# A change to a kernel

A Trainium2 kernel in raw Bass. Each change is traced through the code before it is run; then its result is given, and at the end why.

## The inputs

From the reference program:

~~~python
kernel_name = 'mk_flamingo_gated_d2_seqx_r8_d25e2c'
~~~

The reference program's inputs, by name, type and shape:

~~~text
x: float32 [8, 128, 256]
ctx_2048: float32 [8, 128, 256]
g_xattn: float32 [2]
g_ffn: float32 [2]
L0_xattn_ssm_kernel: float32 [16, 256]
L0_xattn_D: float32 [16]
L0_ffn_w_gate: float32 [256, 64]
L0_ffn_w_shared_up: float32 [256, 128]
L0_ffn_w_shared_down: float32 [64, 256]
L0_ffn_w_up: float32 [64, 256, 64]
L0_ffn_w_down: float32 [64, 32, 256]
L1_xattn_time_decay: float32 [256]
L1_xattn_time_first: float32 [256]
L1_ffn_gate_weight: float32 [8, 256]
L1_ffn_w_gate: float32 [8, 176, 256]
L1_ffn_w_up: float32 [8, 176, 256]
L1_ffn_w_down: float32 [8, 256, 176]
L1_ffn_w_shared_gate: float32 [352, 256]
L1_ffn_w_shared_up: float32 [352, 256]
L1_ffn_w_shared_down: float32 [256, 352]
~~~

## The kernel

This version passes the check below. Parts that the changes do not touch are left out, as marked.

~~~python
from contextlib import ExitStack
import concourse.bass as bass
from concourse import mybir
F32 = mybir.dt.float32
F32R = mybir.dt.float32r
BF16 = mybir.dt.bfloat16
U32 = mybir.dt.uint32
I32 = mybir.dt.int32
ALU = mybir.AluOpType
ACT = mybir.ActivationFunctionType
AX = mybir.AxisListType
P = 128
B, R, C = 8, 128, 256
NT = C // P
HEADS, HD = 16, 8
HG = 4
NHG = HEADS // HG
KW = HD * HD
BLK = NT * HG
LN_EPS = 1e-5
CF = 352
KT = (CF + P - 1) // P
CP = KT * P
E0, H0, TOP0, CAP0, HS0 = 64, 32, 6, 128, 64
ES0 = E0 + HS0 // H0
CH0 = ES0 * H0 // CF
CE0 = CF // H0
UW0 = CH0 * 2 * CF
NK0 = CH0 * KT
E1, H1, TOP1, HS1 = 8, 176, 2, 352
ES1 = E1 + HS1 // H1
CH1 = ES1 * H1 // CF
CE1 = CF // H1
# ... lines 34 to 47 stand in the diff
PIECES0 = (1, 2, 4, 5)
SPLITS0 = (0, 1, 3, 4)
RT0, RT1 = 11, 11
WK = 10
PK = 2
Y0 = 4
# ... lines 54 to 57 left out
def build(nc, small_d, x, ctx_t, ctx_rev, conv_pad, w0, w1, out):
    es = ExitStack()
    with es:
        def sb(name, shape, dt=F32, stack=es):
            return stack.enter_context(nc.sbuf_tensor(name, shape, dt))
        def pb(name, shape):
            return es.enter_context(nc.psum_tensor(name, shape, F32))
        def sem(name):
            return es.enter_context(nc.semaphore(name))
        small = sb("small", [P, SMALL])
        db = small[:, S_D:S_D + HEADS]
        gates_sb = small[:, S_GATE:S_GATE + 4]
        td = small[:, S_TD:S_TD + NT]
        fs = small[:, S_FS:S_FS + NT]
        wg0 = small[:, S_WG0:S_WG1].rearrange("p (t e) -> p t e", t=NT)
# ... lines 73 to 80 stand in the diff
        iota0 = sb("iota0", [P, E0])
        nhalf = sb("nhalf", [P, B])
        gt = sb("gt", [P, 4])
        tdc = sb("tdc", [P, NT])
# ... lines 85 to 94 left out
        xn = sb("xn", [P, C])
        a_stage = ExitStack()
        anti = sb("anti", [P, P], stack=a_stage)
        bstq = sb("bstq", [P, B, 6], stack=a_stage)
        mvq = sb("mvq", [P, B, 2], stack=a_stage)
        veq = sb("veq", [P, B], stack=a_stage)
        rsq = sb("rsq", [P, B], stack=a_stage)
        iota_i = sb("iota_i", [P, E0], I32, stack=a_stage)
        tz = sb("tz", [P, 2, HG, 2 * P], stack=a_stage)
        z = sb("z", [P, NT, HG, B * KW], stack=a_stage)
        qt = sb("qt", [P, NT, B, R], stack=a_stage)
        prod = sb("prod", [P, 4, B * KW], stack=a_stage)
# ... lines 107 to 115 stand in the diff
        av = sb("av", [P, CF])
        hw = sb("hw", [P, 2, CP])
        hT_hi = sb("hT_hi", [P, 2, CP], F32R)
        hT_lo = sb("hT_lo", [P, 2, CP], F32R)
# ... lines 120 to 123 left out
        xn2 = sb("xn2", [P, C])
        yt = xn2[:, :].rearrange("p (t r) -> p t r", t=NT)
        eq = sb("eq", [P, TOP0, E0])
        xT = sb("xT", [P, NT, R])
        xT_hi = sb("xT_hi", [P, 2, NT, R], F32R)
# ... lines 129 to 144 left out
        ve2 = sb("ve2", [P, 1])
        rs2 = sb("rs2", [P, 1])
        U = [pb(f"U{i}", [P, 2, 512]) for i in range(2)]
        HT = [pb(f"HT{i}", [P, 512]) for i in range(2)]
# ... lines 149 to 155 stand in the diff
        def up0(low, t, a, b):
            return (w0_hi, w0_lo)[low][:, t * UW0 + a:t * UW0 + b]
        def up1(low, t, a, b):
            return (w1u_hi, w1u_lo)[low][:, t * UW1 + a:t * UW1 + b]
        def down0(low, k):
            return (w0_hi, w0_lo)[low][:, NT * UW0 + k * C:NT * UW0 + (k + 1) * C]
        def down1_at(k):
            return (k // DPR) * UW0 + (k % DPR) * C
        def down1(low, k):
            return (w0_hi, w0_lo)[low][:, down1_at(k):down1_at(k) + C]
# ... lines 166 to 173 stand in the diff
        s0_hi, s0_lo = sem("s0_hi"), sem("s0_lo")
# ... lines 175 to 181 stand in the diff
        ln_step, var_ok, rstd_ok, xn_ok = sem("ln_step"), sem("var_ok"), sem("rstd_ok"), sem("xn_ok")
        xT_ps, xT_ok, xT_hi_ok, xT_lo_ok = sem("xT_ps"), sem("xT_ok"), sem("xT_hi_ok"), sem("xT_lo_ok")
        lg_ps, nmx_ok, exp_ok, route, mask_ok = sem("lg_ps"), sem("nmx_ok"), sem("exp_ok"), sem("route"), sem("mask_ok")
        pos_ps, g_ok, run_ok = sem("pos_ps"), sem("g_ok"), sem("run_ok")
        up_ps, sil_ok, av_ok, hw_ok = sem("up_ps"), sem("sil_ok"), sem("av_ok"), sem("hw_ok")
        hT_ps, hT_hi_ok, hT_lo_ok, down_ps = sem("hT_ps"), sem("hT_hi_ok"), sem("hT_lo_ok"), sem("down_ps")
        x2_ok, x4_ok, pad_ok, hpad_ok = sem("x2_ok"), sem("x4_ok"), sem("pad_ok"), sem("hpad_ok")
        ln2_step, var2_ok, rstd2_ok, xn2_ok = sem("ln2_step"), sem("var2_ok"), sem("rstd2_ok"), sem("xn2_ok")
# ... lines 190 to 195 stand in the diff
            return t[:, bass.ds(b, 1)].rearrange("p o c -> p (o c)")
        def ctx_of(b):
            if isinstance(b, int):
                return ct[:, :, b, :]
            return ct[:, :, bass.ds(b, 1), :].rearrange("p t o r -> p t (o r)")
        @block.sync
        def _(sp):
# ... lines 203 to 241 stand in the diff
            sp.wait_ge(out_done, 16 * B)
        @block.gpsimd
        def _(pool):
            pool.memset(ident[:], 0.0).then_inc(memset_ok, 1)
            pool.memset(anti[:], 0.0).then_inc(memset_ok, 1)
            pool.memset(tri[:], 1.0).then_inc(memset_ok, 1)
            pool.memset(ones[:], 1.0).then_inc(const_ok, 1)
            pool.memset(nhalf[:], -0.5).then_inc(const_ok, 1)
            pool.iota(iota_i[:], [[1, E0]], base=0, channel_multiplier=0).then_inc(iota_ok, 1)
            pool.wait_ge(memset_ok, 3)
            pool.affine_select(out=ident[:], in_=ident[:], compare_op=ALU.not_equal, fill=1.0, base=0,
                               pattern=[[-1, P]], channel_multiplier=1).then_inc(const_ok, 1)
            pool.affine_select(out=anti[:], in_=anti[:], compare_op=ALU.not_equal, fill=1.0, base=-(P - 1),
                               pattern=[[1, P]], channel_multiplier=1).then_inc(const_ok, 1)
# ... lines 256 to 285 stand in the diff
            def rstd2(b):
                pool.wait_ge(var2_ok, b + 1)
                pool.tensor_tensor(rs2[:], ve2[:], nhalf[:, 0:1], ALU.pow).then_inc(rstd2_ok, 1)
            def xT_low(n, par):
                pool.wait_ge(xT_hi_ok, n + 1)
                pool.tensor_tensor(xT_lo[:, par], xT[:], xT_hi[:, par].bitcast(F32), ALU.subtract)\
                    .then_inc(xT_lo_ok, 1)
            def weigh(q, par, weights, width):
                pool.wait_ge(av_ok, q + 1)
                if not (isinstance(q, int) and q < 2):
                    pool.wait_ge(hT_ps, q - 1)
                experts = CF // width
                pool.tensor_tensor(hw[:, par, 0:CF].rearrange("p (e h) -> p e h", e=experts),
                                   av[:].rearrange("p (e h) -> p e h", e=experts),
                                   weights.unsqueeze(2).to_broadcast([P, experts, width]), ALU.mult)\
                    .then_inc(hw_ok, 1)
            def weigh0(q, c, par):
# ... lines 303 to 312 stand in the diff
                pool.wait_ge(ek_ok, b + 1)
                pool.tensor_tensor(ev[:], ek[:], ctx_of(b), ALU.mult).then_inc(ev_ok, 1)
            def scaled_sum(b, s, count):
                pool.wait_ge(wk, WK * b + count)
                pool.tensor_tensor(s[:, :, 0:R], s[:, :, 0:R], c1[:].unsqueeze(2).to_broadcast([P, NT, R]),
                                   ALU.mult).then_inc(pk, 1)
            def divided(b):
                pool.wait_ge(kT_ps, b + 1)
                pool.sem_inc(passed_pool, 1)
                pool.tensor_copy(yt[:, :, 0:1], ctx_of(b)[:, :, 0:1]).then_inc(y_ok, 1)
                pool.wait_ge(wk, WK * b + WK)
                pool.tensor_tensor(yt[:, :, 1:R], ev[:, :, 1:R], ek[:, :, 1:R], ALU.mult).then_inc(y_ok, 1)
# ... lines 325 to 335 stand in the diff
                        if not first:
                            rstd2(b - 1)
                        rstd(b + 1)
# ... lines 339 to 342 left out
                    if k == CH0 - LAG:
# ... lines 344 to 346 left out
                    (weigh1 if last and c < LAG else weigh0)(q + k, c, tile_par)
                    if k == 2 and not first:
                        own_terms(b - 1)
# ... lines 350 to 367 stand in the diff
                    step0(2 * i + (k + 1), 1 - k, False, False)
            step0(B - 1, 1, False, True)
            def step1(b, par, first, last):
                q = CH1 * b + (Q1 + LAG)
                for k in range(CH1 if not last else CH1 - LAG):
# ... lines 373 to 382 left out
                    if k == CH1 - LAG:
                        pool.wait_ge(g_ok, b + (B + 2))
                    weigh1(q + k, (k + LAG) % CH1, par if k < CH1 - LAG else 1 - par)
                    if k == 1 and first:
                        own_terms(B - 1)
                    if first:
                        for m in DOWNS1[k]:
                            low_down1(m)
# ... lines 391 to 393 left out
            with pool.Fori(0, (B - 2) // 2) as i:
# ... lines 395 to 398 left out
        def _(act):
            act.wait_ge(small_in, 16)
            act.activation(gt[:], gates_sb, ACT.Tanh).then_inc(setup_act, 1)
# ... lines 402 to 405 left out
            act.activation(c1[:], umax[:], ACT.Exp, scale=-1.0).then_inc(setup_act, 1)
            act.activation(c2[:], umin[:], ACT.Exp).then_inc(setup_act, 1)
            for b in range(B):
# ... lines 409 to 424 stand in the diff
            def exp1(b):
                act.wait_ge(nmx_ok, b + 1)
                act.activation(es0[:, 0:E1], LG1, ACT.Exp, bias=nmx[:, 0:1]).then_inc(exp_ok, 1)
            def ek_of(b):
                act.wait_ge(kT_ps, b + 1)
                act.activation(ek[:].rearrange("p t r -> p (t r)"), TURN, ACT.Exp).then_inc(ek_ok, 1)
            def silu(q, par):
                act.wait_ge(up_ps, q + 1)
                if not (isinstance(q, int) and q == 0):
                    act.wait_ge(av_ok, q)
                act.activation(sil[:], U[par][:, 0, 0:CF], ACT.Silu).then_inc(sil_ok, 1)
            def high(q, par):
                act.wait_ge(hT_ps, q + 1)
# ... lines 438 to 464 stand in the diff
                        else:
                            exp0(b + 1)
                        if not first:
                            ek_of(b - 1)
            turned(0, 0)
            exp0(0)
# ... lines 471 to 478 stand in the diff
                    step0(2 * i + (k + 1), 1 - k, False, False)
            step0(B - 1, 1, False, True)
            def step1(b, par, first, last):
                q = CH1 * b + (Q1 + LAG)
                for k in range(CH1 if not last else CH1 - LAG):
                    upar = (CH1 * par + LAG + k) % 2
# ... lines 485 to 488 left out
                    if first:
                        for m in DOWNS1[k]:
                            split_down1(m)
# ... lines 492 to 500 left out
            with act.Fori(0, (B - 2) // 2) as i:
# ... lines 502 to 505 left out
        def _(pe):
            def turn(dst, src):
                return pe.transpose(dst, src, ident[:])
            pe.wait_ge(const_ok, 5)
            def q_turn(b):
                pe.wait_ge(qn_ok, b + 1)
                if b >= 4:
                    pe.wait_ge(qT_ok, b - 3)
# ... lines 514 to 554 stand in the diff
                    mm = pe.matmul(dst, xT[:, t, :], w[:, t, :], start=(t == 0), stop=(t == NT - 1))
                mm.then_inc(lg_ps, 1)
            def places(b):
                pe.wait_ge(mask_ok, b + 1)
                pe.wait_ge(run_ok, b + 1)
                pe.matmul(PS, tri[:], maskb[:], start=True, stop=False)
                pe.matmul(PS, ones[:], run[:], start=False, stop=True).then_inc(pos_ps, 1)
# ... lines 562 to 572 stand in the diff
                                       start=(i == 0), stop=(i == len(parts) - 1))
                mm.then_inc(up_ps, 1)
            def turn_h(q, par):
                pe.wait_ge(hw_ok, q + 1)
                if not (isinstance(q, int) and q < 2):
                    pe.wait_ge(hT_lo_ok, q - 1)
                for k in range(KT):
# ... lines 580 to 597 stand in the diff
            def yT(b):
                pe.wait_ge(y_ok, 2 * b + 2)
                for t in range(NT):
                    mm = turn(TURN[:, t * P:(t + 1) * P], yt[:, t, :])
                mm.then_inc(yT_ps, 1)
            def step0(b, par, first, last):
                q = CH0 * b + LAG
                for k in range(CH0):
                    c = (k + LAG) % CH0
                    if k < CH0 - LAG:
                        up(q + k, b, par, c, c % 2, up0)
                    elif last:
                        if c == 0:
                            pe.wait_ge(s1_lo, NU1)
# ... lines 612 to 617 left out
                    down(q + (k - LAG), (c + 1) % 2, k, CH0, down0, (x2_ok, b) if k == 0 and not first else None)
# ... lines 619 to 622 left out
                    if k == CH0 - LAG and not last:
                        places(b + 1)
                if not first:
# ... lines 626 to 632 stand in the diff
                    places(0)
            turn_h(0, 0)
            step0(0, 0, True, False)
            with pe.Fori(0, (B - 2) // 2) as i:
# ... lines 637 to 639 left out
            def step1(b, par, first, last):
                q = CH1 * b + (Q1 + LAG)
                for k in range(CH1 if not last else CH1 - LAG):
                    c, own = (k + LAG) % CH1, k < CH1 - LAG
                    upar = (CH1 * par + LAG + k) % 2
                    up(q + k, b + (B if own else B + 1), par if own else 1 - par, c, upar, up1)
# ... lines 646 to 648 left out
                    if first:
                        pe.wait_ge(s1_lo, NU1 + KT * (k + 1))
                    down(q + (k - LAG), 1 - upar, k, CH1, down1,
# ... lines 652 to 660 left out
            with pe.Fori(0, (B - 2) // 2) as i:
# ... lines 662 to 664 left out
            for c in range(CH1 - LAG, CH1):
                q = Q_END - CH1 + c
                if c < CH1 - 1:
                    turn_h(q + 1, (q + 1) % 2)
                down(q, q % 2, c, CH1, down1)
        @block.vector
        def _(dve):
# ... lines 672 to 681 left out
            dve.sem_inc(prod_ok, Y0)
            def z_of(hg, h):
                rows = cr[:, 0, :, bass.ds(hg * (HG * HD) + h * HD, HD)]
                dve.tensor_tensor(z[:, 0, h, :].rearrange("p (b i j) -> p b i j", b=B, i=HD),
                                  rows.unsqueeze(3).to_broadcast([P, B, HD, HD]),
                                  rows.unsqueeze(2).to_broadcast([P, B, HD, HD]), ALU.mult).then_inc(z_dve, 1)
            def tap_0(hg, h):
                block0 = dyn(tz[:, :, h, 0:P], hg % 2 if isinstance(hg, int) else hg & 1)
                dve.scalar_tensor_tensor(out=block0, in0=anti[:], scalar=db[:, bass.ds(hg * HG + h, 1)],
                                         in1=block0, op0=ALU.mult, op1=ALU.add).then_inc(toep_ok, 1)
# ... lines 692 to 701 stand in the diff
            dve.wait_ge(qstep, B)
            for b in range(B):
# ... lines 704 to 709 stand in the diff
                                  ALU.subtract, ALU.mult).then_inc(qn_ok, 1)
            dve.wait_ge(qT_ok, B)
            def sum_rows(hg, k):
                h, t = k // NT, k % NT
                dve.wait_ge(prod_ok, BLK * hg + (k + 1 + Y0))
                dve.tensor_reduce(oc[:, t, :, bass.ds(hg * (HG * HD) + h * HD, HD)],
                                  prod[:, k % 4, :].rearrange("p (b i j) -> p b j i", b=B, i=HD),
                                  AX.X, ALU.add).then_inc(oc_ok, 1)
            def step(hg, last):
                for k in range(BLK):
                    h, t = k // NT, k % NT
                    dve.wait_ge(conv_ps, BLK * hg + (k + 1))
                    if k >= 4:
                        dve.wait_ge(oc_ok, BLK * hg + (k - 3))
                    q = qt[:, t, :, bass.ds(hg * (HG * HD) + h * HD, HD)]
                    dve.tensor_tensor(prod[:, k % 4, :].rearrange("p (b i j) -> p b i j", b=B, i=HD),
                                      Y[k % Y0].rearrange("p (b i j) -> p b i j", b=B, i=HD),
                                      q.unsqueeze(3).to_broadcast([P, B, HD, HD]), ALU.mult)\
                        .then_inc(prod_ok, 1)
# ... lines 729 to 735 stand in the diff
                sum_rows(hg, BLK - 1)
                dve.wait_ge(oc_ok, BLK * (hg + 1))
            with dve.Fori(0, NHG - 1) as hg:
                step(hg, False)
            step(NHG - 1, True)
            def tile_of(b):
                return dyn(xs, b)
# ... lines 743 to 748 left out
            def normed(n, b):
                if not (isinstance(n, int) and n == 0):
                    dve.wait_ge(xT_ps, n)
                dve.wait_ge(rstd_ok, n + 1)
                dve.tensor_scalar(xn[:], tile_of(b), mv[:, 0:1], rs[:, 0:1], ALU.subtract, ALU.mult)\
# ... lines 754 to 760 stand in the diff
            stats(0, 0, x1_ok, 1)
            add_conv(1)
            add_conv(2)
# ... lines 764 to 770 left out
            dve.memset(hw[:, :, CF:CP], 0.0).then_inc(pad_ok, 1)
            dve.wait_ge(pad_ok, 4)
            def best(top, experts, at):
                after(dve.max(v8[:], sc[:, 0:experts]), route, at + 1)
                after(dve.max_index(i8[:], v8[:], sc[:, 0:experts]), route, at + 2)
                after(dve.tensor_copy(f8[:], i8[:]), route, at + 3)
                dve.tensor_tensor(eq[:, 0:top, 0:experts],
                                  iota0[:, 0:experts].unsqueeze(1).to_broadcast([P, top, experts]),
                                  f8[:, 0:top].unsqueeze(2).to_broadcast([P, top, experts]),
                                  ALU.is_equal).then_inc(route, 1)
            def chosen(top, experts, at):
                dve.wait_ge(route, at + 4)
                after(dve.tensor_reduce(mask[:, 0:experts], eq[:, 0:top, 0:experts].rearrange("p k e -> p e k"),
                                        AX.X, ALU.add), route, at + 5)
            def route0(b):
                at = RT0 * b
                dve.wait_ge(exp_ok, b + 1)
                after(dve.tensor_scalar(sc[:], es0[:], 1.0, None, ALU.add), route, at + 1)
                after(dve.reciprocal(sc[:], sc[:]), route, at + 2)
                best(TOP0, E0, at + 2)
# ... lines 791 to 793 left out
            def scores0(b):
                at = RT0 * b + 7
                dve.tensor_tensor(msc[:], mask[:], sc[:], ALU.mult).then_inc(route, 1)
                dve.tensor_reduce(den[:], v8[:, 0:TOP0], AX.X, ALU.add).then_inc(route, 1)
                dve.wait_ge(route, at + 2)
                dve.reciprocal(rden[:], den[:]).then_inc(route, 1)
            def weights0(b, par):
                at = RT0 * b + 10
                dve.wait_ge(pos_ps, b + 1)
                if not (isinstance(b, int) and b == 0):
                    dve.wait_ge(hw_ok, CH0 * b - CH0 + 1)
                dve.wait_ge(route, at)
                after(dve.scalar_tensor_tensor(out=g[:, par, 0:E0], in0=PS, scalar=float(CAP0), in1=msc[:],
                                               op0=ALU.is_lt, op1=ALU.mult), route, at + 1)
                dve.tensor_scalar(g[:, par, 0:E0], g[:, par, 0:E0], rden[:, 0:1], None, ALU.mult).then_inc(g_ok, 1)
# ... lines 809 to 812 left out
            def route1(b):
                at = RT1 * b + RT0 * B
                dve.wait_ge(exp_ok, b + (B + 1))
                after(dve.tensor_reduce(den[:], es0[:, 0:E1], AX.X, ALU.add), route, at + 1)
                after(dve.reciprocal(rden[:], den[:]), route, at + 2)
                after(dve.tensor_scalar(sc[:, 0:E1], es0[:, 0:E1], rden[:, 0:1], None, ALU.mult), route, at + 3)
                best(TOP1, E1, at + 3)
            def weights1(b, par):
                at = RT1 * b + RT0 * B
                chosen(TOP1, E1, at + 3)
                dve.tensor_tensor(msc[:, 0:E1], mask[:, 0:E1], sc[:, 0:E1], ALU.mult).then_inc(route, 1)
                dve.tensor_reduce(den[:], v8[:, 0:TOP1], AX.X, ALU.add).then_inc(route, 1)
                dve.wait_ge(route, at + 10)
                after(dve.reciprocal(rden[:], den[:]), route, at + 11)
                dve.tensor_scalar(g1[:, par, 0:E1], msc[:, 0:E1], rden[:, 0:1], None, ALU.mult).then_inc(g_ok, 1)
            def act_of(q, par):
                dve.wait_ge(sil_ok, q + 1)
                if not (isinstance(q, int) and q == 0):
                    dve.wait_ge(hw_ok, q)
                dve.tensor_tensor(av[:], sil[:], U[par][:, 1, 0:CF], ALU.mult).then_inc(av_ok, 1)
            def low(q, par):
                dve.wait_ge(hT_hi_ok, q + 1)
                dve.tensor_tensor(hT_lo[:, par], HT[par][:, 0:CP], hT_hi[:, par].bitcast(F32), ALU.subtract)\
                    .then_inc(hT_lo_ok, 1)
            def add(q, b, gate, done):
                dve.wait_ge(down_ps, q)
                dve.scalar_tensor_tensor(out=tile_of(b), in0=DN[:, 0:C], scalar=gt[:, gate:gate + 1],
                                         in1=tile_of(b), op0=ALU.mult, op1=ALU.add).then_inc(done, 1)
# ... lines 841 to 847 left out
            def normed2(b):
                dve.wait_ge(rstd2_ok, b + 1)
                dve.tensor_scalar(xn2[:], tile_of(b), mv2[:, 0:1], rs2[:, 0:1], ALU.subtract, ALU.mult)\
                    .then_inc(xn2_ok, 1)
            def scan(b, dst, src, ready):
                dve.wait_ge(*ready)
                for t in range(NT):
                    dve.tensor_tensor_scan(dst[:, t, 1:R + 1], dc[:, t:t + 1].to_broadcast([P, R]),
                                           src[:, t, :], 0.0, ALU.mult, ALU.add).then_inc(wk, 1)
            def with_own(b, own, s, count):
                dve.wait_ge(pk, PK * b + count)
                for t in range(NT):
                    dve.scalar_tensor_tensor(out=own[:, t, :], in0=own[:, t, :], scalar=c2[:, t:t + 1],
                                             in1=s[:, t, 0:R], op0=ALU.mult, op1=ALU.add).then_inc(wk, 1)
# ... lines 862 to 864 left out
            def add_y(b):
                dve.wait_ge(yT_ps, b + 1)
                dve.scalar_tensor_tensor(out=tile_of(b), in0=TURN, scalar=gt[:, 1:2],
                                         in1=tile_of(b), op0=ALU.mult, op1=ALU.add).then_inc(x3_ok, 1)
            def step0(b, par, first, last):
                q = CH0 * b + LAG
                def act(k):
                    act_of(q + k, (k + LAG) % 2)
                def low_of(k):
                    low(q + (k - 2), (k + LAG) % 2)
# ... lines 875 to 879 left out
                else:
                    stats(b + 1, b + 1, x1_ok, B)
# ... lines 882 to 929 left out
            low(0, 0)
            step0(0, 0, True, False)
            with dve.Fori(0, (B - 2) // 2) as i:
# ... lines 933 to 935 left out
            def step1(b, par, first, last):
                q = CH1 * b + (Q1 + LAG)
                last_b = B - 1
                def act(k):
                    act_of(q + k, (CH1 * par + LAG + k) % 2)
                def low_of(k):
                    low(q + (k - 2), (CH1 * par + LAG + k) % 2)
# ... lines 943 to 982 left out
            with dve.Fori(0, (B - 2) // 2) as i:
# ... lines 984 to 986 left out
_SHAPE = (B, R, C)
def kernel(x, ctx_2048, g_xattn, g_ffn, L0_xattn_ssm_kernel, L0_xattn_D, L0_ffn_w_gate, L0_ffn_w_shared_up,
# ... lines 989 to 997 left out
    def rows_first(a):
        return a.reshape(-1, P, C).transpose(1, 0, 2).reshape(P, -1)
    x = np.asarray(x)
    ctx = np.asarray(ctx_2048).transpose(2, 0, 1).reshape(NT, P, B, R)
    ctx_t = ctx.transpose(1, 0, 2, 3)
# ... lines 1003 to 1005 left out
    def gate_value(gate, value, chunks):
        both = np.stack([gate.reshape(C, chunks, CF), value.reshape(C, chunks, CF)], axis=2)
        return channels_first(both.reshape(C, -1))
    def padded_rows(w, chunks):
        w = np.concatenate([w.reshape(chunks, CF, C), np.zeros((chunks, CP - CF, C), f32)], axis=1)
        return rows_first(w)
    up0, sh0 = np.asarray(L0_ffn_w_up), np.asarray(L0_ffn_w_shared_up)
    w0 = np.concatenate([
        gate_value(np.concatenate([up0[:, :, :H0].transpose(1, 0, 2).reshape(C, -1), sh0[:, HS0:]], axis=1),
                   np.concatenate([up0[:, :, H0:].transpose(1, 0, 2).reshape(C, -1), sh0[:, :HS0]], axis=1), CH0),
        padded_rows(np.concatenate([np.asarray(L0_ffn_w_down).reshape(-1, C), np.asarray(L0_ffn_w_shared_down)]), CH0),
    ], axis=1)
    gate1 = np.concatenate([np.asarray(L1_ffn_w_gate).reshape(-1, C), np.asarray(L1_ffn_w_shared_gate)]).T
    value1 = np.concatenate([np.asarray(L1_ffn_w_up).reshape(-1, C), np.asarray(L1_ffn_w_shared_up)]).T
    down1 = np.concatenate([np.asarray(L1_ffn_w_down).transpose(0, 2, 1).reshape(-1, C),
                            np.asarray(L1_ffn_w_shared_down).T])
    w1 = np.concatenate([gate_value(gate1, value1, CH1), padded_rows(down1, CH1)], axis=1)
# ... lines 1023 to 1029 left out
    arrays = {"small": small, "x": x, "ctx_t": ctx_t, "ctx_rev": ctx_rev, "conv_pad": conv_pad, "w0": w0, "w1": w1}
# ... lines 1031 to 1037 left out
~~~

## The check

Each version is built for the chip and then run in the instruction-level simulator with its race detector on. The run must end, and the outputs must be finite and agree with the reference within bounds. A version can fail by a data race, a semaphore race, a deadlock, NaN or inf, wrong values, a read of memory that it has not written, or a refusal by the build. The simulator fills memory that was never written with NaN and refuses most reads of bytes that still belong to an earlier tile.

## Change 1, to the kernel above

~~~diff
--- before.py
+++ after.py
@@ -34,14 +34,20 @@
 UW1 = CH1 * 2 * CF
 NK1 = CH1 * KT
 Q1 = CH0 * B
-SL = 4
-PC0 = (NT * UW0 + NK0 * C) // (NHG * SL)
-PCU1 = NT * UW1 // (SL * B)
-NU1 = SL * B
-PCD1 = C
+L0 = 4
+W0 = NT * UW0 + NK0 * C
+NP0 = 16
+PC0 = W0 // NP0
+NPZ, NPL = 2, 3
+GR1 = 4
+NU1 = GR1 * B
+PCU1 = NT * UW1 // NU1
 ND1 = NK1
-DPR = (UW0 // 2) // C
+DPR = 3 * KT
+D1_OVER = -(-DPR * C // (2 * CF))
 DP0 = ND1 - 2 * KT
+DOWNS0 = [list(range(a, b)) for a, b in ((0, 0), (0, 0), (0, 2), (2, 4), (4, 6), (6, DP0))]
+Z0_POOL = (1, 2, 3)
 LAG = 3
 Q_END = Q1 + CH1 * B
 DOWNS1 = [list(range(DP0 + a, DP0 + b)) for a, b in ((0, 2), (2, 2), (2, 4), (4, ND1 - DP0), (0, 0))]
@@ -73,8 +79,10 @@
         wg1 = small[:, S_WG1:SMALL].rearrange("p (t e) -> p t e", t=NT)
         xs = sb("xs", [P, B, C])
         w0_hi = sb("w0_hi", [P, NT * UW0 + NK0 * C], F32R)
-        w0_lo = sb("w0_lo", [P, NT * UW0 + NK0 * C], F32R)
-        stage1 = sb("stage1", [P, SL, PCD1])
+        w0_in_place = ExitStack()
+        w0_raw = sb("w0_raw", [P, W0], stack=w0_in_place)
+        w0_in_place.close()
+        w0_lo = sb("w0_lo", [P, W0], F32R)
         ident = sb("ident", [P, P])
         tri = sb("tri", [P, P], BF16)
         ones = sb("ones", [P, P], BF16)
@@ -107,9 +115,11 @@
         oc = sb("oc", [P, NT, B, R], stack=a_stage)
         cr = sb("cr", [P, NT, B, R], stack=a_stage)
         qn = oc[:].rearrange("p t b r -> p (t b r)").rearrange("p (b c) -> p b c", b=B)
-        stage0 = sb("stage0", [P, SL, PC0], stack=a_stage)
         a_stage.close()
         w1u_hi = sb("w1u_hi", [P, NT * UW1], F32R)
+        w1_in_place = ExitStack()
+        w1_raw = sb("w1_raw", [P, NT * UW1], stack=w1_in_place)
+        w1_in_place.close()
         w1u_lo = sb("w1u_lo", [P, NT * UW1], F32R)
         ct = sb("ct", [P, NT, B, R])
         sil = sb("sil", [P, CF])
@@ -149,7 +159,7 @@
         DN = pb("DN", [P, 512])
         M0 = pb("M0", [P, 512])
         Y = [U[0][:, 0, :], U[0][:, 1, :], U[1][:, 0, :], U[1][:, 1, :]]
-        M = [M0, HT[0], HT[1], DN]
+        M = [M0, HT[0], HT[1], DN] + Y
         TURN, LG, PS = M0[:, 0:C], M0[:, C:C + E0], M0[:, C + E0:C + 2 * E0]
         g1 = g[:, :, E0 - E1:E0 - E1 + ES1]
         LG1 = M0[:, C:C + E1]
@@ -166,8 +176,9 @@
         ctx_in = [sem(f"ctx_in{i}") for i in range(NT)]
         x_in, small_in, ct_in, out_done = sem("x_in"), sem("small_in"), sem("ct_in"), sem("out_done")
         toep0_in, toep_in = sem("toep0_in"), sem("toep_in")
-        stage0_in = [sem(f"stage0_in{i}") for i in range(SL)]
-        stage1_in = [sem(f"stage1_in{i}") for i in range(SL)]
+        w0_in = [sem(f"w0_in{i}") for i in range(L0)]
+        w1_in = [sem(f"w1_in{i}") for i in range(L0)]
+        down1_in = [sem(f"down1_in{j}") for j in range(CH1)]
         memset_ok, const_ok, iota_ok = sem("memset_ok"), sem("const_ok"), sem("iota_ok")
         passed_dve, passed_pool = sem("passed_dve"), sem("passed_pool")
         setup_dve, setup_act = sem("setup_dve"), sem("setup_act")
@@ -175,7 +186,7 @@
         s1_hi, s1_lo = sem("s1_hi"), sem("s1_lo")
         qstep, qvar_ok, qrstd_ok, qn_ok = sem("qstep"), sem("qvar_ok"), sem("qrstd_ok"), sem("qn_ok")
         qT_ps, qT_ok = sem("qT_ps"), sem("qT_ok")
-        toep_ok, z_dve, z_pool = sem("toep_ok"), sem("z_dve"), sem("z_pool")
+        toep_ok, z_dve, z_pool, z0_pool = sem("toep_ok"), sem("z_dve"), sem("z_pool"), sem("z0_pool")
         conv_ps, oc_ok = sem("conv_ps"), sem("oc_ok")
         prod_ok = sem("prod_ok")
         oT_ps, x1_ok = sem("oT_ps"), sem("x1_ok")
@@ -190,6 +201,9 @@
         kT_ps, ek_ok, ev_ok, wk, pk = sem("kT_ps"), sem("ek_ok"), sem("ev_ok"), sem("wk"), sem("pk")
         y_ok, yT_ps, x3_ok = sem("y_ok"), sem("yT_ps"), sem("x3_ok")
         block = es.enter_context(nc.Block())
+        def z_dve_count(hg, h):
+            own = [i for i in range(HG) if i not in Z0_POOL]
+            return HG + len(own) * (hg - 1) + own.index(h) + 1 if hg else h + 1
         def dyn(t, b):
             if isinstance(b, int):
                 return t[:, b]
@@ -203,39 +217,30 @@
             def toeplitz(hg, signal):
                 src = bass.AP(conv_pad.tensor, hg * (HG * 3 * P), [[1, P], [3 * P, HG], [1, 2 * P]])
                 sp.dma_start(tz[:, hg % 2], src).then_inc(signal, 16)
-            def pieces0(grp):
-                for k in range(SL):
-                    if grp > 0:
-                        sp.wait_ge(s0_lo, SL * (grp - 1) + k + 1)
-                    at = (grp * SL + k) * PC0
-                    sp.dma_start(stage0[:, k, :], w0[:, at:at + PC0]).then_inc(stage0_in[k], 16)
             sp.dma_start(small[:], small_d).then_inc(small_in, 16)
             sp.dma_start(cr[:, 0], ctx_rev[:, 0]).then_inc(ctx_in[0], 16)
+            sp.dma_start(xs[:], x.rearrange("b r c -> r b c")).then_inc(x_in, 16)
             toeplitz(0, toep0_in)
             sp.dma_start(cr[:, 1], ctx_rev[:, 1]).then_inc(ctx_in[1], 16)
-            sp.dma_start(xs[:], x.rearrange("b r c -> r b c")).then_inc(x_in, 16)
             toeplitz(1, toep_in)
-            pieces0(0)
+            for i in range(L0):
+                part = slice(i * W0 // L0, (i + 1) * W0 // L0)
+                sp.dma_start(w0_raw[:, part], w0[:, part]).then_inc(w0_in[i], 16)
             for hg in range(2, NHG):
-                pieces0(hg - 1)
                 sp.wait_ge(toep_in, 16 * (hg - 1))
                 sp.wait_ge(conv_ps, BLK * (hg - 1))
                 toeplitz(hg, toep_in)
-            pieces0(NHG - 1)
             sp.wait_ge(x1_ok, B)
-            sp.wait_ge(s0_lo, NHG * SL)
-            def piece1(k, at, width):
-                sp.dma_start(stage1[:, k, 0:width], w1[:, bass.ds(at, width)]).then_inc(stage1_in[k], 16)
-            for k in range(SL):
-                piece1(k, k * PCU1, PCU1)
-            sp.dma_start(ct[:], ctx_t).then_inc(ct_in, 16)
-            with sp.Fori(1, B) as i:
-                for k in range(SL):
-                    sp.wait_ge(s1_lo, SL * i + (k + 1 - SL))
-                    piece1(k, (SL * i + k) * PCU1, PCU1)
-            for m in range(ND1):
-                sp.wait_ge(s1_lo, NU1 + m + 1 - SL)
-                piece1(m % SL, NT * UW1 + m * PCD1, PCD1)
+            for i in range(L0):
+                part = slice(i * NT * UW1 // L0, (i + 1) * NT * UW1 // L0)
+                sp.dma_start(w1_raw[:, part], w1[:, part]).then_inc(w1_in[i], 16)
+                if i == 0:
+                    sp.dma_start(ct[:], ctx_t).then_inc(ct_in, 16)
+            sp.wait_ge(up_ps, CH0 * (B - 1) + D1_OVER)
+            for j in range(CH1):
+                at, n = down1_at(KT * j), KT * C
+                sp.dma_start(w0_raw[:, at:at + n], w1[:, NT * UW1 + j * n:NT * UW1 + (j + 1) * n])\
+                    .then_inc(down1_in[j], 16)
             with sp.Fori(0, B) as b:
                 sp.wait_ge(x4_ok, b + 1)
                 sp.dma_start(out[bass.ds(b, 1)].rearrange("b r c -> r (b c)"), dyn(xs, b)).then_inc(out_done, 16)
@@ -256,30 +261,32 @@
             pool.affine_select(out=tri[:], in_=tri[:], compare_op=ALU.is_gt, fill=0.0, base=0,
                                pattern=[[1, P]], channel_multiplier=-1).then_inc(const_ok, 1)
             pool.wait_ge(const_ok, 5)
-            def z_of(hg, h):
-                rows = cr[:, 1, :, bass.ds(hg * (HG * HD) + h * HD, HD)]
-                pool.tensor_tensor(z[:, 1, h, :].rearrange("p (b i j) -> p b i j", b=B, i=HD),
+            def z_of(t, hg, h, signal):
+                rows = cr[:, t, :, bass.ds(hg * (HG * HD) + h * HD, HD)]
+                pool.tensor_tensor(z[:, t, h, :].rearrange("p (b i j) -> p b i j", b=B, i=HD),
                                    rows.unsqueeze(3).to_broadcast([P, B, HD, HD]),
-                                   rows.unsqueeze(2).to_broadcast([P, B, HD, HD]), ALU.mult).then_inc(z_pool, 1)
-            def low0(m, k):
+                                   rows.unsqueeze(2).to_broadcast([P, B, HD, HD]), ALU.mult).then_inc(signal, 1)
+            def low0(m):
                 pool.wait_ge(s0_hi, m + 1)
                 at = bass.ds(m * PC0, PC0)
-                pool.tensor_tensor(w0_lo[:, at], stage0[:, k, :], w0_hi[:, at].bitcast(F32),
+                pool.tensor_tensor(w0_lo[:, at], w0_raw[:, at], w0_hi[:, at].bitcast(F32),
                                    ALU.subtract).then_inc(s0_lo, 1)
-            pool.wait_ge(ctx_in[1], 16)
-            z_of(0, 0)
-            z_of(0, 1)
             pool.wait_ge(qvar_ok, 1)
             pool.tensor_tensor(rsq[:], veq[:], nhalf[:], ALU.pow).then_inc(qrstd_ok, 1)
-            z_of(0, 2)
-            z_of(0, 3)
+            pool.wait_ge(ctx_in[1], 16)
+            pool.wait_ge(ctx_in[0], 16)
+            for h in range(HG):
+                z_of(1, 0, h, z_pool)
             with pool.Fori(0, NHG - 1) as hg:
                 for h in range(HG):
-                    low0(SL * hg + h, h)
                     pool.wait_ge(conv_ps, BLK * hg + NT * (h + 1))
-                    z_of(hg + 1, h)
-            for k in range(SL):
-                low0(SL * (NHG - 1) + k, k)
+                    z_of(1, hg + 1, h, z_pool)
+                    if h in Z0_POOL:
+                        z_of(0, hg + 1, h, z0_pool)
+                    if h < NPZ:
+                        low0(NPZ * hg + h)
+            for m in range(NPZ * (NHG - 1), NP0):
+                low0(m)
             def rstd(n):
                 pool.wait_ge(var_ok, n + 1)
                 pool.tensor_tensor(rs[:], ve[:], nhalf[:, 0:1], ALU.pow).then_inc(rstd_ok, 1)
@@ -303,10 +310,10 @@
                 weigh(q, c % 2, g[:, par, c * CE0:(c + 1) * CE0], H0)
             def weigh1(q, c, par):
                 weigh(q, (CH1 * par + c) % 2, g1[:, par, c * CE1:(c + 1) * CE1], H1)
-            def low_up1(m, k):
+            def low_up1(m):
                 pool.wait_ge(s1_hi, m + 1)
                 at = bass.ds(m * PCU1, PCU1)
-                pool.tensor_tensor(w1u_lo[:, at], stage1[:, k, 0:PCU1], w1u_hi[:, at].bitcast(F32),
+                pool.tensor_tensor(w1u_lo[:, at], w1_raw[:, at], w1u_hi[:, at].bitcast(F32),
                                    ALU.subtract).then_inc(s1_lo, 1)
             def own_terms(b):
                 pool.wait_ge(ct_in, 16)
@@ -325,11 +332,10 @@
             def low_down1(k):
                 pool.wait_ge(s1_hi, NU1 + k + 1)
                 at = down1_at(k)
-                pool.tensor_tensor(w0_lo[:, at:at + C], stage1[:, k % SL, :], w0_hi[:, at:at + C].bitcast(F32),
+                pool.tensor_tensor(w0_lo[:, at:at + C], w0_raw[:, at:at + C], w0_hi[:, at:at + C].bitcast(F32),
                                    ALU.subtract).then_inc(s1_lo, 1)
             def step0(b, par, first, last):
                 q = CH0 * b + LAG
-                downs = iter(range(DP0))
                 for k in range(CH0):
                     c, tile_par = (k + LAG) % CH0, par if k < CH0 - LAG else 1 - par
                     if k == 0:
@@ -350,18 +356,17 @@
                     if k == 3 and not first:
                         scaled_sum(b - 1, sa, 4)
                     if last:
-                        for m in range(2 if k < 3 else 1):
-                            low_down1(next(downs))
+                        for m in DOWNS0[k]:
+                            low_down1(m)
                     elif k in PIECES0:
-                        j = PIECES0.index(k)
-                        low_up1(SL * b + (SL + j), j)
+                        low_up1(GR1 * b + (GR1 + PIECES0.index(k)))
             rstd(0)
             xT_low(0, 0)
             pool.wait_ge(g_ok, 1)
             for c in range(LAG):
                 weigh0(c, c, 0)
-            for j in range(SL):
-                low_up1(j, j)
+            for m in range(GR1):
+                low_up1(m)
             step0(0, 0, True, False)
             with pool.Fori(0, (B - 2) // 2) as i:
                 for k in range(2):
@@ -409,16 +414,15 @@
                 act.wait_ge(qT_ps, b + 1)
                 act.activation(qt[:, :, b, :], M[b % 4][:, 0:C].rearrange("p (t r) -> p t r", t=NT),
                                ACT.Copy).then_inc(qT_ok, 1)
-            with act.Fori(0, NHG) as grp:
-                for k in range(SL):
-                    act.wait_ge(stage0_in[k], 16 * (grp + 1))
-                    act.activation(w0_hi[:, bass.ds((grp * SL + k) * PC0, PC0)], stage0[:, k, :],
-                                   ACT.Copy).then_inc(s0_hi, 1)
+            for i in range(L0):
+                act.wait_ge(w0_in[i], 16)
+                for m in range(i * NP0 // L0, (i + 1) * NP0 // L0):
+                    at = slice(m * PC0, (m + 1) * PC0)
+                    act.activation(w0_hi[:, at], w0_raw[:, at], ACT.Copy).then_inc(s0_hi, 1)
             def turned(n, par):
                 act.wait_ge(xT_ps, n + 1)
                 act.activation(xT[:].rearrange("p t r -> p (t r)"), TURN, ACT.Copy).then_inc(xT_ok, 1)
-                act.wait_ge(xT_ok, n + 1)
-                act.activation(xT_hi[:, par], xT[:], ACT.Copy).then_inc(xT_hi_ok, 1)
+                act.activation(xT_hi[:, par].rearrange("p t r -> p (t r)"), TURN, ACT.Copy).then_inc(xT_hi_ok, 1)
             def exp0(b):
                 act.wait_ge(lg_ps, b + 1)
                 act.activation(es0[:], LG, ACT.Exp, scale=-1.0).then_inc(exp_ok, 1)
@@ -438,27 +442,26 @@
                 if not (isinstance(q, int) and q < 2):
                     act.wait_ge(down_ps, q - 1)
                 act.activation(hT_hi[:, par], HT[par][:, 0:CP], ACT.Copy).then_inc(hT_hi_ok, 1)
-            def split_up1(group, j):
-                act.wait_ge(stage1_in[j], 16 * (group + 1))
-                act.activation(w1u_hi[:, bass.ds((SL * group + j) * PCU1, PCU1)], stage1[:, j, 0:PCU1], ACT.Copy)\
-                    .then_inc(s1_hi, 1)
+            def split_up1(m):
+                at = bass.ds(m * PCU1, PCU1)
+                act.activation(w1u_hi[:, at], w1_raw[:, at], ACT.Copy).then_inc(s1_hi, 1)
             def split_down1(k):
-                act.wait_ge(stage1_in[k % SL], 16 * (B + k // SL + 1))
-                act.activation(w0_hi[:, down1_at(k):down1_at(k) + C], stage1[:, k % SL, :], ACT.Copy)\
-                    .then_inc(s1_hi, 1)
+                if k % KT == 0:
+                    act.wait_ge(down1_in[k // KT], 16)
+                at = down1_at(k)
+                act.activation(w0_hi[:, at:at + C], w0_raw[:, at:at + C], ACT.Copy).then_inc(s1_hi, 1)
             def step0(b, par, first, last):
                 q = CH0 * b + LAG
-                downs = iter(range(DP0))
                 for k in range(CH0):
                     silu(q + k, (k + LAG) % 2)
                     high(q + (k - 2), (k + LAG) % 2)
                     if k == 1:
                         turned(b + 1, 1 - par)
                     if last:
-                        for m in range(2 if k < 3 else 1):
-                            split_down1(next(downs))
+                        for m in DOWNS0[k]:
+                            split_down1(m)
                     elif k in SPLITS0:
-                        split_up1(b + 1, SPLITS0.index(k))
+                        split_up1(GR1 * b + (GR1 + SPLITS0.index(k)))
                     if k == 1:
                         if last:
                             exp1(0)
@@ -471,8 +474,10 @@
             for c in range(LAG):
                 silu(c, c % 2)
             high(0, 0)
-            for j in range(SL):
-                split_up1(0, j)
+            for i in range(L0):
+                act.wait_ge(w1_in[i], 16)
+            for m in range(GR1):
+                split_up1(m)
             step0(0, 0, True, False)
             with act.Fori(0, (B - 2) // 2) as i:
                 for k in range(2):
@@ -514,41 +519,44 @@
                 for t in range(NT):
                     mm = turn(M[b % 4][:, t * P:(t + 1) * P], qn[:, b, t * P:(t + 1) * P])
                 mm.then_inc(qT_ps, 1)
+            def conv(hg, h, t):
+                k = NT * h + t
+                tap, bank = tz[:, hg % 2, h], Y[k % Y0]
+                if t == 0:
+                    pe.wait_ge(toep_ok, HG * hg + h + 1)
+                    if hg > 0 and h in Z0_POOL:
+                        pe.wait_ge(z0_pool, len(Z0_POOL) * (hg - 1) + Z0_POOL.index(h) + 1)
+                    else:
+                        pe.wait_ge(z_dve, z_dve_count(hg, h))
+                else:
+                    pe.wait_ge(z_pool, HG * hg + h + 1)
+                pe.wait_ge(prod_ok, BLK * hg + k + 1)
+                if t == 0:
+                    mm = pe.matmul(bank, tap[:, 0:P], z[:, 0, h, :], start=True, stop=True)
+                else:
+                    pe.matmul(bank, tap[:, P:2 * P], z[:, 0, h, :], start=True, stop=False)
+                    mm = pe.matmul(bank, tap[:, 0:P], z[:, 1, h, :], start=False, stop=True)
+                mm.then_inc(conv_ps, 1)
+            conv(0, 0, 0)
             for b in range(B):
                 q_turn(b)
-            with pe.Fori(0, NHG // 2) as i:
-                for par in range(2):
-                    hg = 2 * i + par
-                    for h in range(HG):
-                        k = NT * h
-                        pe.wait_ge(toep_ok, HG * hg + h + 1)
-                        pe.wait_ge(z_dve, HG * hg + h + 1)
-                        pe.wait_ge(prod_ok, BLK * hg + k + 1)
-                        pe.matmul(Y[k % Y0], tz[:, par, h, 0:P], z[:, 0, h, :], start=True, stop=True)\
-                            .then_inc(conv_ps, 1)
-                        pe.wait_ge(z_pool, HG * hg + h + 1)
-                        pe.wait_ge(prod_ok, BLK * hg + k + 2)
-                        pe.matmul(Y[(k + 1) % Y0], tz[:, par, h, P:2 * P], z[:, 0, h, :], start=True, stop=False)
-                        pe.matmul(Y[(k + 1) % Y0], tz[:, par, h, 0:P], z[:, 1, h, :], start=False, stop=True)\
-                            .then_inc(conv_ps, 1)
+            conv(0, 0, 1)
+            for hg in range(NHG):
+                for h in range(1 if hg == 0 else 0, HG):
+                    for t in range(NT):
+                        conv(hg, h, t)
             pe.wait_ge(oc_ok, BLK * NHG)
-            def o_turn(b):
-                if b >= 4:
-                    pe.wait_ge(x1_ok, b - 3)
+            for b in range(B):
                 for t in range(NT):
-                    mm = turn(M[b % 4][:, t * P:(t + 1) * P], oc[:, t, b, :])
+                    mm = turn(M[b][:, t * P:(t + 1) * P], oc[:, t, b, :])
                 mm.then_inc(oT_ps, 1)
-            for b in range(B):
-                o_turn(b)
             def pre(n):
                 pe.wait_ge(xn_ok, n + 1)
-                if isinstance(n, int) and n == 0:
-                    pe.wait_ge(x1_ok, B)
                 for t in range(NT):
                     mm = turn(TURN[:, t * P:(t + 1) * P], xn[:, t * P:(t + 1) * P])
                 mm.then_inc(xT_ps, 1)
             def logits(n, w, dst):
-                pe.wait_ge(xT_ok, n + 1)
+                pe.wait_ge(xT_hi_ok, n + 1)
                 if not (isinstance(n, int) and n == 0):
                     pe.wait_ge(exp_ok, n)
                 for t in range(NT):
@@ -562,11 +570,14 @@
             def up(q, n, xpar, c, upar, w):
                 if not (isinstance(q, int) and q < 2):
                     pe.wait_ge(av_ok, q - 1)
+                if isinstance(q, int) and q < 2:
+                    pe.wait_ge(x1_ok, B - 2 + 2 * q)
                 if c == 0:
                     pe.wait_ge(xT_hi_ok, n + 1)
-                    pe.wait_ge(xT_lo_ok, n + 1)
                 parts = [(xT_hi, t, low) for t in range(NT) for low in (0, 1)] + [(xT_lo, t, 0) for t in range(NT)]
                 for i, (xp, t, low) in enumerate(parts):
+                    if c == 0 and i == 2 * NT:
+                        pe.wait_ge(xT_lo_ok, n + 1)
                     for half in range(2):
                         a = (2 * c + half) * CF
                         mm = pe.matmul(U[upar][:, half, 0:CF], xp[:, xpar, t, :], w(low, t, a, a + CF),
@@ -580,18 +591,19 @@
                     mm = turn(HT[par][:, k * P:(k + 1) * P], hw[:, par, k * P:(k + 1) * P])
                 mm.then_inc(hT_ps, 1)
             def down(q, par, c, chunks, w, free=None):
-                pe.wait_ge(hT_lo_ok, q + 1)
+                pe.wait_ge(hT_hi_ok, q + 1)
                 if free:
                     pe.wait_ge(*free)
-                for k in range(KT):
-                    for i, (h, low) in enumerate(((hT_hi, 0), (hT_hi, 1), (hT_lo, 0))):
-                        mm = pe.matmul(DN[:, 0:C], h[:, par, k * P:(k + 1) * P], w(low, c * KT + k),
-                                       start=(c == 0 and k == 0 and i == 0),
-                                       stop=(c == chunks - 1 and k == KT - 1 and i == 2))
+                parts = [(hT_hi, k, low) for k in range(KT) for low in (0, 1)] + [(hT_lo, k, 0) for k in range(KT)]
+                for i, (h, k, low) in enumerate(parts):
+                    if i == 2 * KT:
+                        pe.wait_ge(hT_lo_ok, q + 1)
+                    mm = pe.matmul(DN[:, 0:C], h[:, par, k * P:(k + 1) * P], w(low, c * KT + k),
+                                   start=(c == 0 and i == 0), stop=(c == chunks - 1 and i == len(parts) - 1))
                 mm.then_inc(down_ps, 1)
             def kT(b):
                 pe.wait_ge(xn2_ok, b + 1)
-                pe.wait_ge(xT_ok, b + 3)
+                pe.wait_ge(xT_hi_ok, b + 3)
                 for t in range(NT):
                     mm = turn(TURN[:, t * P:(t + 1) * P], xn2[:, t * P:(t + 1) * P])
                 mm.then_inc(kT_ps, 1)
@@ -626,7 +638,7 @@
                     yT(b - 1)
             pre(0)
             logits(0, wg0, LG)
-            pe.wait_ge(s0_lo, NHG * SL)
+            pe.wait_ge(s0_lo, NP0)
             for c in range(LAG):
                 up(c, 0, 0, c, c % 2, up0)
                 if c == 0:
@@ -692,10 +704,6 @@
             dve.wait_ge(ctx_in[0], 16)
             for h in range(HG):
                 z_of(0, h)
-            dve.wait_ge(const_ok, 5)
-            dve.wait_ge(toep0_in, 16)
-            for h in range(HG):
-                tap_0(0, h)
             dve.wait_ge(x_in, 16)
             for b in range(B):
                 dve.bn_stats(bstq[:, b, :], xs[:, b, :]).then_inc(qstep, 1)
@@ -704,6 +712,10 @@
                 dve.bn_aggr(mvq[:, b, :], bstq[:, b, :]).then_inc(qstep, 1)
             dve.wait_ge(qstep, 2 * B)
             dve.tensor_scalar(veq[:], mvq[:, :, 1], LN_EPS, None, ALU.add).then_inc(qvar_ok, 1)
+            dve.wait_ge(const_ok, 5)
+            dve.wait_ge(toep0_in, 16)
+            for h in range(HG):
+                tap_0(0, h)
             dve.wait_ge(qrstd_ok, 1)
             for b in range(B):
                 dve.tensor_scalar(qn[:, b, :], xs[:, b, :], mvq[:, b, 0:1], rsq[:, b:b + 1],
@@ -729,7 +741,8 @@
                     if k == 0 and not last:
                         dve.wait_ge(toep_in, 16 * (hg + 1))
                     if t == NT - 1 and not last:
-                        z_of(hg + 1, h)
+                        if h not in Z0_POOL:
+                            z_of(hg + 1, h)
                         tap_0(hg + 1, h)
                     if k > 0:
                         sum_rows(hg, k - 1)
@@ -754,7 +767,7 @@
                     .then_inc(xn_ok, 1)
             def add_conv(b):
                 dve.wait_ge(oT_ps, b + 1)
-                dve.scalar_tensor_tensor(out=xs[:, b, :], in0=M[b % 4][:, 0:C], scalar=gt[:, 0:1],
+                dve.scalar_tensor_tensor(out=xs[:, b, :], in0=M[b][:, 0:C], scalar=gt[:, 0:1],
                                          in1=xs[:, b, :], op0=ALU.mult, op1=ALU.add).then_inc(x1_ok, 1)
             dve.wait_ge(setup_act, 5)
             add_conv(0)
~~~

### Trace

1. Hunks in order.
- Constants: 16 w0 pieces of 816, 32 w1 pieces of 220, DPR 9, D1_OVER, DOWNS0, Z0_POOL.
- SBUF: `w0_raw` opened and closed before `w0_lo`; `w1_raw` likewise before `w1u_lo`; `stage0`, `stage1` dropped.
- PSUM: `M` gains the four `Y` banks.
- Semaphores: `w0_in`, `w1_in`, `down1_in`, `z0_pool`, and a helper `z_dve_count`.
- sync: whole-part loads, x earlier, down1 loaded after an `up_ps` wait.
- gpsimd: takes `z[:,0,h]` for h=1..3 of later groups; pieces read from raw.
- scalar: splits from raw; `xT_hi` read from TURN.
- tensor: `conv` unrolled, first conv ahead of the q turns, `o_turn` without waits, waits moved in `pre`, `logits`, `up`, `down`, `kT`.
- vector: tap_0 later, `z_of` only for h=0, `add_conv` from `M[b]`.

2. Numbers. UW0 = 4224, W0 = 8448+4608 = 13056, PC0 = 816; a part is 3264 = 4 pieces, so `range(i * NP0 // L0, ...)` covers exactly the part waited for. UW1 = 3520, PCU1 = 7040/32 = 220. ND1 = 15, DP0 = 9. DOWNS0 gives 0..8 and DOWNS1 gives 9..14, each once and in order. D1_OVER = ceil(2304/704) = 4.

3. Do `w0_raw` and `w0_lo` share bytes piece for piece? The stack is closed and a tensor of equal size is opened next, the pattern by which `a_stage` is reused, so they coincide. `low0` reads `w0_raw[:, at]` and writes `w0_lo[:, at]` at the same elements, an exact in-place subtract. Its `wait_ge(s0_hi, m + 1)` puts it after the ScalarE read of the same bytes, and ScalarE waited `w0_in[i]` at 16. Pool trips: hg=0 takes m=0,1; hg=2 takes 4,5; the tail takes 6..15. PE's `wait_ge(s0_lo, NP0)` needs all 16. Settled.

4. `w1_raw` lies in bytes of the a_stage tensors. The a_stage sum is now 58432 bytes; `w1u_hi` takes 0..28160, `w1_raw` 28160..56320, `ct` 56320..64512. So the loads overwrite qt, prod, oc and cr. Can a reader still be live? The sync queue holds `wait_ge(x1_ok, B)`; the eighth add_conv follows the o turns, which follow `oc_ok` 32, hence every conv, every z and every product. The old `s0_lo` wait guarded stage0, which is no longer there. ScalarE writes `w1u_hi` only after `w1_in`, so it inherits the order. Space falls, since both staging buffers go and raw tensors share bytes.

5. down1 into w0 bytes. Pieces 0..8 land at 0..2304 and 9..14 at 4224..5760; each j covers 768 contiguous columns because DPR is a multiple of KT. Bytes up to 2304 hold chunks 0..3 of up0's t=0 half; the second range holds chunks 0..2 of t=1. The wait is `up_ps` at 42+4 = 46, that is q=45, tile 7 chunk 3 finished. Chunks 4 and 5 begin at 2816 and 7040, untouched; down0 weights begin at 8448. `split_down1` writes `w0_hi` after `down1_in`, which inherits that wait. Could it hang? up q=45 is k=0 of the last step0, while ScalarE first waits `down1_in[0]` at k=2. No circle. In step1, PE at k=3 needs s1_lo 44 (pieces to 11): 9,10 come at k=0, 11,12 at k=2. At k=4 it needs 47: 13,14 come at k=3, and Pool's weigh1 there needs the up and the `turn_h` of k=3, both ahead of PE's wait.

6. z handover. z_dve: 4 for group 0, then one per group, so `z_dve_count(hg,0)` = 4+hg; at hg=3 that is 7 of 7. z0_pool: 3*(hg-1)+index+1, at hg=3, h=3: 9 of 9. Pool overwrites `z[:,0,h]` after `conv_ps` 8hg+2(h+1), when both t convs that read it are done. DVE's h=0 rewrite follows `conv_ps` 8hg+2. Pool's new read of `cr[:,0]` is covered by the added `pool.wait_ge(ctx_in[0], 16)`. Sound.

7. Start order. `conv(0,0,0)` needs toep_ok 1, z_dve 1 and prod_ok 1; prod_ok starts at 4. tap_0(0,·) waits const_ok and toep0_in, nothing from PE. q turns need qn, which needs Pool's rsq, now ahead of its z work. `conv(0,0,1)` needs z_pool 1. A middle conv, hg=1 k=3 (n=11), waits prod_ok 12, that is 8 products, so conv 7's bank is read out. Nothing circular.

8. Pool inside its loop waits on s0_hi: ScalarE splits after the eight qT copies, whose turns precede `conv(0,0,1)`. The w0 loads sit behind no wait on the sync queue. It progresses.

9. o turns. Eight banks M0, HT0, HT1, DN, Y0..Y3, so no reuse among them. Y is free at oc_ok 32, because each sum follows its product. DVE reads of bank b and PE writes of other banks cannot collide, since the Trainium skill's PSUM page confines collision to one bank and quadrant. Who protects the next writer? `pre(0)` writes M0: xn follows stats(0,0,x1_ok,1), which is after add_conv(0). up(0) writes U[0] = M[4], M[5] after `x1_ok` 6; up(1) writes U[1] after 8. HT0 is first written by turn_h(0,0), after up(1) on PE, and DN later still. The middle of the add_conv sequence is left out; the old `pre(0)` waited for all eight before logits, so none of them depends on logits.

10. `xT_hi` read from TURN: a second ScalarE PSUM read of M0. Could PE write LG in that bank meanwhile? `logits` now waits `xT_hi_ok` n+1, and `kT` waits b+3, the same tile as before. Rounding TURN gives the same value as rounding its fp32 copy. Pool's `xT_low` and PE's logits read `xT` having waited only for xT_hi_ok. Is the xT write finished? The two activations are consecutive on ScalarE, which the skill's TensorE page calls strict FIFO; the second's completion stands behind the first's. There is no read-after-write between the two any more, so the dropped `xT_ok` wait is not needed.

11. `up` and `down` waits. xT_lo is first used at part 4 = 2*NT, where the wait stands; hT_lo at part 6 = 2*KT likewise. `high` still waits down_ps q-1 before rewriting `hT_hi`, and `low` follows `high`, so hT_lo is free too. HT reuse keeps hT_lo_ok q-1. Start falls on c=0, i=0 and stop on the final part: one DN group, with `x2_ok` (in layer 1 after its first tile, `x4_ok`) before it restarts.

12. w1 up pieces: m=0..3 first, then 4b+4+j; b=6 ends at 31. up1 waits s1_lo 32. Counts agree.

13. Weighing: no step left a fault. The riskiest new access is the down1 load over `w0_lo` and the split over `w0_hi` while tile 7 still runs; `sp.wait_ge(up_ps, CH0 * (B - 1) + D1_OVER)` closes it. Residual doubt lies in the left-out vector lines and in how the race detector treats the xT order. The forecast is a pass.

Verdict before the run: it passes the check (chance of passing: 86 in 100).

### Result

The version passed the check.

## Why change 1 passed

A near version failed with a data race:

~~~text
PsumBankConflict: PSUM bank conflict (core 0): PE WRITE(M0) and the earlier Activation READ(M0) both use PSUM bank 7, partitions 0-31, and nothing orders them: the earlier instruction is Activation instruction #31 and engine PE is only synchronized with Activation instructions through #30.
Prior Instruction I-801 : ACT Activation out=[dt.float32r@xT_hi_set:[[512, 128], [1, 256]]] in=[dt.float32@M0_set:[[512, 128], [1, 256]], 0, 1, 0] func=ActivationFunctionType.Copy  update:S[xT_hi_ok]++1
[cut]
~~~

From that version to this one:

~~~diff
--- before.py
+++ after.py
@@ -557,5 +557,5 @@
                 mm.then_inc(xT_ps, 1)
             def logits(n, w, dst):
-                pe.wait_ge(xT_ok, n + 1)
+                pe.wait_ge(xT_hi_ok, n + 1)
                 if not (isinstance(n, int) and n == 0):
                     pe.wait_ge(exp_ok, n)
~~~

The easiest place to break is bank M0. `turned` now reads TURN twice on ScalarE: once into `xT`, incrementing `xT_ok`, then again into `xT_hi`, incrementing `xT_hi_ok`. LG is another slice of the same bank, and `logits` writes it right after. Before the change the second activation read `xT` in SBUF, so `xT_ok` marked the last read of M0 in `turned` and sufficed. Now `pe.wait_ge(xT_hi_ok, n + 1)` in `logits` holds the write until the second read is done.

The near version differs only there: it waits `xT_ok`. Its message names the later read, I-801, with output `xT_hi_set`, input `M0_set` and update `xT_hi_ok`, as Activation instruction #31, while PE is synchronized only through #30. That fits a wait met by the first activation. The part of the message shown does not print the PE instruction; it is likely the first `logits` matmul, which follows the one wait that differs.

The deciding rule is in the message and in the Trainium skill's PSUM page: two engines must not touch one bank and quadrant unordered, whatever the columns. Waiting for the second activation also covers the `xT` write, because ScalarE is strict FIFO by that page. The near version's effect on a chip is not run; the page says such a collision raises an error and can corrupt the read.

The trace in hindsight. The forecast was right. Step 10 decided it: it found the second ScalarE read of M0, asked whether PE could write LG meanwhile, and closed that with the `xT_hi_ok` wait, the line the near version lacks. Step 13 nevertheless ranked the down1 load as riskiest.

Step 5 only says bytes where its offsets, such as 2304, count fp32 columns. Recounted: the stage sum of 58432 bytes, the `up_ps` target 46, `s1_lo` 44 and 47, `z0_pool` 9, and the `x1_ok` thresholds 6 and 8.

The pass settles, for the checker, the doubt over ordering `xT` through `xT_hi_ok` alone and the left-out vector lines. Step 9 rested partly on those lines, and step 3 on the layout of the closed stack, which the printed code implies but does not show.

To carry over. When a change makes an engine read a PSUM bank a second time, check that every later writer of any column of that bank and quadrant on another engine is ordered behind the last read, not only the first.
